# A change to a kernel

A Trainium2 kernel in raw Bass. Each change is traced through the code before it is run; then its result is given, and at the end why.

## The inputs

From the reference program:

~~~python
kernel_name = 'mk_conv_preact_d1_conv_nchw384_f7a290'
_drawn_inputs = setup_inputs
def setup_inputs(seed: int = 0):
    np.random.seed(seed)
    _w = jnp.asarray
    def _rec_inputs():
        import jax
        import jax.numpy as jnp
        _gk = jax.random.key(seed)
        x = 7.572e-06 + 1 * jax.random.normal(jax.random.fold_in(_gk, 1), (32, 384, 28, 28), jnp.float32)
        return x
    x = _rec_inputs()
    def _L0_conv_setup():
        import jax, jax.numpy as jnp
        import numpy as np
        B, C, H, W = (32, 384, 28, 28)
        E, HID, K = (4, 384, 2)
        key = jax.random.key(seed)
        ks = jax.random.split(key, 5)
        x = jax.random.normal(ks[0], (B, C, H, W), jnp.float32)
        gate_w = jax.random.normal(ks[1], (C, E), jnp.float32) * 0.02
        gate_b = jnp.zeros((E,), jnp.float32)
        w1 = jax.random.normal(ks[2], (E, HID, C), jnp.float32) * 0.02
        b1 = jnp.zeros((E, HID), jnp.float32)
        w2 = jax.random.normal(ks[3], (E, C, HID), jnp.float32) * 0.02
        b2 = jnp.zeros((E, C), jnp.float32)
        return {'x': x, 'gate_w': gate_w, 'gate_b': gate_b, 'w1': w1, 'b1': b1, 'w2': w2, 'b2': b2}
    _L0_conv_all = _L0_conv_setup()
    _L0_conv_in = {k: v for k, v in _L0_conv_all.items() if k in ('gate_w', 'gate_b', 'w1', 'b1', 'w2', 'b2', )}
    del _L0_conv_all
    return {
        "x": x,
        "L0_conv_gate_w": _L0_conv_in["gate_w"],
        "L0_conv_gate_b": _L0_conv_in["gate_b"],
        "L0_conv_w1": _L0_conv_in["w1"],
        "L0_conv_b1": _L0_conv_in["b1"],
        "L0_conv_w2": _L0_conv_in["w2"],
        "L0_conv_b2": _L0_conv_in["b2"],
    }
def setup_inputs(seed=0):
    import zlib
    import numpy as np
    out = dict(_drawn_inputs(seed))
    spreads = {'L0_conv_gate_b': (0.0, 0.1), 'L0_conv_b1': (0.0, 0.1), 'L0_conv_b2': (0.0, 0.1)}
    factors = {}
    for name, (base, spread) in spreads.items():
        noise = np.random.default_rng([zlib.crc32(name.encode()), seed]).standard_normal(out[name].shape)
        drawn = base * np.exp(spread * noise) if base else spread * noise
        out[name] = jnp.asarray(drawn.astype(out[name].dtype))
    for name, factor in factors.items():
        out[name] = (out[name] * factor).astype(out[name].dtype)
    return out
~~~

## The kernel

This version passes the check below. Parts that the changes do not touch are left out, as marked.

~~~python
import concourse.bass as bass
from concourse import mybir
from contextlib import ExitStack
B, C, PIX = 32, 384, 784
E, HID = 4, 384
P = 128
NJ = C // P
NK = HID // P
HALVES = 2
HALF = PIX // HALVES
T = 512
TILES = B * PIX // T
SLOTS = 3
GROUPS_PER_32 = 8
GN_EPS = 1e-5
QUART = PIX // 4
GJ = -(-QUART // 32)
ROWS = E + 1
UNITS = TILES * E
CHUNKS = UNITS * NK
TILE_CHUNKS = E * NK
ZB = 4
RING = 2 * NK
HIDS = 3
EARLY = 5
WARM = 9
SCAN_LINKS = 35
LEAD = 26
def pieces(t):
    parts, at = [], T * t
    while at < T * (t + 1):
        b, lo = divmod(at, PIX)
        n = min(PIX - lo, T * (t + 1) - at)
        parts.append((b, lo, n, at - T * t))
        at += n
    return parts
PIECES = [len(pieces(t)) for t in range(TILES)]
def parts_to(t):
    return sum(PIECES[:t + 1])
def slot_parts(t):
    return sum(PIECES[t % 2:t + 1:2])
def first_tile(n):
    return n * PIX // T
def last_tile(n):
    return ((n + 1) * PIX - 1) // T
def conv_moe(nc, x, gate_w, gate_b, w1, b1, w2, b2, out):
    f32, f32r, i32 = mybir.dt.float32, mybir.dt.float32r, mybir.dt.int32
    ALU, ACT, AX = mybir.AluOpType, mybir.ActivationFunctionType, mybir.AxisListType
# ... lines 49 to 51 left out
    with ctx:
        def sb(name, shape, dt=f32):
            return ctx.enter_context(nc.sbuf_tensor(name, shape, dt))
        def pb(name, shape):
            return ctx.enter_context(nc.psum_tensor(name, shape, f32))
        def sem(name):
            return ctx.enter_context(nc.semaphore(name))
# ... lines 59 to 67 left out
        gw_pad = sb("gw_pad", [P, NJ, 32])
        gb = sb("gb", [P, E])
# ... lines 70 to 75 left out
        w_in = sb("w_in", [P, 3, NJ * HID])
        slab = NJ * HID
        def slab_of(tile, i):
            return tile[:, i * slab:(i + 1) * slab]
# ... lines 80 to 82 left out
        w1_in = [slab_of(rows_flat, 0), slab_of(rows_flat, 1), slab_of(res_flat, 0), w_in[:, 0]]
        w2_in = [res_flat[:, NJ * T:NJ * T + slab], slab_of(hid_flat, 0), w_in[:, 1], w_in[:, 2]]
        early = rows[:, 1, 0:EARLY]
        st6 = sb("st6", [P, NJ * HALVES, 6])
        st = sb("st", [P, 2, 32])
        stT = sb("stT", [P, 2, GROUPS_PER_32, 4])
        pad = sb("pad", [1, 1])
# ... lines 90 to 98 left out
        norm = sb("norm", [P, 2, 32])
        lg_rows = sb("lg_rows", [P, GJ * 32])
        lg_pix = sb("lg_pix", [P, GJ, 32])
        lg = sb("lg", [P, GJ, E])
        lg_max = sb("lg_max", [P, GJ])
        ex = sb("ex", [P, GJ, E])
        ssum = sb("ssum", [P, GJ])
        score = sb("score", [P, GJ, E])
        pair_hi = sb("pair_hi", [P, GJ, 2])
        pair_lo = sb("pair_lo", [P, GJ, 2])
        top1 = sb("top1", [P, GJ])
        top2 = sb("top2", [P, GJ])
        mid = sb("mid", [P, 2, GJ])
        gap = sb("gap", [P, GJ])
        zexp = sb("zexp", [P, GJ])
        den = sb("den", [P, GJ])
        w_second = sb("w_second", [P, GJ])
        wpix = sb("wpix", [P, GJ, 32])
        wrow = sb("wrow", [P, GJ * 32])
        wtmp = sb("wtmp", [P, GJ, E])
        order = sb("order", [P, GJ, E])
        pick = sb("pick", [P, GJ, E])
        pick_max = sb("pick_max", [P, GJ])
        onehot = sb("onehot", [P, 2, GJ, E])
        rest = sb("rest", [P, GJ, E])
# ... lines 124 to 126 left out
        present = sb("present", [P, 2 * E])
# ... lines 128 to 133 left out
        g_ps = pb("g_ps", [P, 512])
        rows_dram = nc.dram_tensor("rows_dram", (32, B * PIX), f32).ap()
# ... lines 136 to 157 left out
        wrow_ready = sem("wrow_ready")
        rows_written = sem("rows_written")
# ... lines 160 to 162 left out
        gap_ready = sem("gap_ready")
        gexp_ready = sem("gexp_ready")
# ... lines 165 to 172 left out
                self.gate_ready = sem(pre + "gate_ready")
                self.gate_copied = sem(pre + "gate_copied")
                self.logit_ready = sem(pre + "logit_ready")
                self.exp_ready = sem(pre + "exp_ready")
                self.cnt_ready = sem(pre + "cnt_ready")
                self.cnt_summed = sem(pre + "cnt_summed")
        main = Sems("")
        scan = Sems("scan_")
        scan_step = sem("scan_step")
        scan_free = sem("scan_free")
        def half(h):
            return slice(h * HALF, (h + 1) * HALF)
        def load_x(sp, s, b, q, h):
            sp.dma_start(x_raw[:, q, :, half(h)], x_v[b][:, :, half(h)]).then_inc(s.x_loaded[q][h], 16)
        class Links:
            def __init__(self, eng, s, base):
                self.eng, self.s, self.base, self.n = eng, s, base, 0
            def inc(self, ins):
                self.n += 1
                ins.then_inc(self.s, 1)
            def wait(self):
                self.eng.wait_ge(self.s, self.base + self.n)
            def link(self, ins):
                self.inc(ins)
                self.wait()
        def stats(dve, s, loads, q, h, lk):
            dve.wait_ge(s.x_loaded[q][h], loads * 16)
            for j in range(NJ):
                ins = nc.vector.bn_stats(st6[:, HALVES * j + h], x_raw[:, q, j, half(h)])
            lk.inc(ins)
        def group_stats(dve, s, n, lk):
            lk.wait()
            nc.vector.memset(pad[:, :], 0.0)
            lk.link(nc.vector.bn_aggr(st[:, :, 0], st6[:, :, :].rearrange("p a b -> p (a b)")))
            lk.link(nc.vector.transpose(stT[:, :, :, :].rearrange("p a g f -> p (a g f)"),
                                        st[:, :, :].rearrange("p a b -> p (a b)")))
            lk.link(nc.vector.tensor_reduce(gsum[:, :], stT[:, 0], AX.X, ALU.add))
            lk.link(nc.vector.tensor_scalar(gmean[:, :], gsum[:, :], 0.25, None, ALU.mult))
            lk.link(nc.vector.tensor_tensor(dev[:, :, :], stT[:, 0],
                                            gmean[:, :].unsqueeze(2).to_broadcast([P, GROUPS_PER_32, 4]),
                                            ALU.subtract))
            lk.link(nc.vector.tensor_tensor(dev2[:, :, :], dev[:, :, :], dev[:, :, :], ALU.mult))
            lk.link(nc.vector.tensor_tensor(dev[:, :, :], dev2[:, :, :], stT[:, 1], ALU.add))
            lk.link(nc.vector.tensor_reduce(gvar[:, :], dev[:, :, :], AX.X, ALU.add))
            nc.vector.tensor_scalar(gvar_eps[:, :], gvar[:, :], 0.25, GN_EPS, ALU.mult,
                                    ALU.add).then_inc(s.var_ready, 1)
# ... lines 219 to 221 left out
        def norm_columns(dve, s, n, lk):
            lk.inc(nc.vector.tensor_copy(back[:, 0], gmean[:, :].unsqueeze(2).to_broadcast([P, GROUPS_PER_32, 4])))
            dve.wait_ge(s.rstd_ready, n + 1)
            lk.link(nc.vector.tensor_copy(back[:, 1], rstd[:, :].unsqueeze(2).to_broadcast([P, GROUPS_PER_32, 4])))
            lk.link(nc.vector.transpose(norm[:, :, :].rearrange("p a b -> p (a b)"),
                                        back[:, :, :, :].rearrange("p a g f -> p (a g f)")))
        def normalise(dve, s, n, q, lo, hi):
            xs = x_raw[:, q, :, lo:hi]
            nc.vector.tensor_scalar(xs, xs, norm[:, 0, 0:1], norm[:, 1, 0:1],
                                    ALU.subtract, ALU.mult).then_inc(s.xn_ready, 1)
        def split_x_hi(act, t, i):
            b, lo, n, at = pieces(t)[i]
            act.wait_ge(main.xn_ready, HALVES * b + (1 if lo + n <= HALF or t == 0 else 2))
            if t >= 2:
                act.wait_ge(z_ready, TILE_CHUNKS * (t - 1))
            nc.scalar.copy(x_hi[:, t % 2, :, at:at + n], x_raw[:, b % SLOTS, :, lo:lo + n]).then_inc(
                main.xhi_ready, 1)
        def split_x_lo(dve, t, i):
            b, lo, n, at = pieces(t)[i]
            dve.wait_ge(main.xhi_ready, parts_to(t - 1) + i + 1)
            nc.vector.tensor_tensor(x_lo[:, t % 2, :, at:at + n], x_raw[:, b % SLOTS, :, lo:lo + n],
                                    x_hi[:, t % 2, :, at:at + n].bitcast(f32), ALU.subtract).then_inc(
                main.xlo_ready, 1)
        def gate_product(pe, s, n, q):
            pe.wait_ge(s.xn_ready, HALVES * (n + 1))
            for j in range(NJ):
                for g in range(4):
                    ins = nc.tensor.matmul(g_ps[32 * g:32 * (g + 1), 0:QUART], gw_pad[:, j],
                                           x_raw[:, q, j, g * QUART:(g + 1) * QUART],
                                           start=(j == 0), stop=(j == NJ - 1), tile_position=(0, 32 * g))
            ins.then_inc(s.gate_ready, 1)
        def gate_copy(act, s, n):
            act.wait_ge(s.gate_ready, n + 1)
            nc.scalar.copy(lg_rows[:, 0:QUART], g_ps[:, 0:QUART]).then_inc(s.gate_copied, 1)
        def over_experts(ap):
            return ap.unsqueeze(2).to_broadcast([P, GJ, E])
        def over_pixels(ap):
            return ap.unsqueeze(1).to_broadcast([P, GJ, E])
        def gate_logits(dve, s, n, lk):
            dve.wait_ge(s.gate_copied, n + 1)
            lk.link(nc.vector.transpose(lg_pix[:, :, :].rearrange("p c r -> p (c r)"), lg_rows[:, :]))
            lk.link(nc.vector.tensor_tensor(lg[:, :, :], lg_pix[:, :, 0:E], over_pixels(gb[:, :]), ALU.add))
            lk.link(nc.vector.tensor_reduce(lg_max[:, :], lg[:, :, :], AX.X, ALU.max))
            nc.vector.tensor_tensor(lg[:, :, :], lg[:, :, :], over_experts(lg_max[:, :]),
                                    ALU.subtract).then_inc(s.logit_ready, 1)
        def gate_exp(act, s, n):
            act.wait_ge(s.logit_ready, n + 1)
            nc.scalar.activation(ex[:, :, :], lg[:, :, :], ACT.Exp).then_inc(s.exp_ready, 1)
        def gate_top2(dve, s, n, lk):
            dve.wait_ge(s.exp_ready, n + 1)
            lk.link(nc.vector.tensor_reduce(ssum[:, :], ex[:, :, :], AX.X, ALU.add))
            lk.link(nc.vector.reciprocal(lg_max[:, :], ssum[:, :]))
            lk.link(nc.vector.tensor_tensor(score[:, :, :], ex[:, :, :], over_experts(lg_max[:, :]), ALU.mult))
            lk.inc(nc.vector.tensor_tensor(pair_hi[:, :, :], score[:, :, 0:2], score[:, :, 2:4], ALU.max))
            lk.link(nc.vector.tensor_tensor(pair_lo[:, :, :], score[:, :, 0:2], score[:, :, 2:4], ALU.min))
            lk.inc(nc.vector.tensor_tensor(top1[:, :], pair_hi[:, :, 0], pair_hi[:, :, 1], ALU.max))
            lk.inc(nc.vector.tensor_tensor(mid[:, 0], pair_hi[:, :, 0], pair_hi[:, :, 1], ALU.min))
            lk.link(nc.vector.tensor_tensor(mid[:, 1], pair_lo[:, :, 0], pair_lo[:, :, 1], ALU.max))
            lk.link(nc.vector.tensor_tensor(top2[:, :], mid[:, 0], mid[:, 1], ALU.max))
        def gate_gap(dve):
            nc.vector.tensor_tensor(gap[:, :], top2[:, :], top1[:, :], ALU.subtract).then_inc(gap_ready, 1)
        def gate_gap_exp(act, n):
            act.wait_ge(gap_ready, n + 1)
            nc.scalar.activation(zexp[:, :], gap[:, :], ACT.Exp).then_inc(gexp_ready, 1)
        def gate_weights(dve, n, lk):
            dve.wait_ge(gexp_ready, n + 1)
            lk.link(nc.vector.tensor_scalar(den[:, :], zexp[:, :], 1.0, None, ALU.add))
            lk.link(nc.vector.reciprocal(wpix[:, :, E], den[:, :]))
            lk.link(nc.vector.tensor_tensor(w_second[:, :], zexp[:, :], wpix[:, :, E], ALU.mult))
        def gate_coefs(lk, ready):
            lk.inc(nc.vector.tensor_tensor(wpix[:, :, 0:E], over_pixels(present[:, 0:E]),
                                           over_experts(wpix[:, :, E]), ALU.mult))
            lk.link(nc.vector.tensor_tensor(wtmp[:, :, :], over_pixels(present[:, E:2 * E]),
                                            over_experts(w_second[:, :]), ALU.mult))
            lk.link(nc.vector.tensor_tensor(wpix[:, :, 0:E], wpix[:, :, 0:E], wtmp[:, :, :], ALU.add))
            nc.vector.transpose(wrow[:, :], wpix[:, :, :].rearrange("p c r -> p (c r)")).then_inc(ready, 1)
        def count_picks(dve, lk):
            for rank, (sc, top) in enumerate(((score, top1), (rest, top2))):
                lk.link(nc.vector.tensor_tensor(pick[:, :, :], sc[:, :, :], over_experts(top[:, :]), ALU.is_equal))
                lk.link(nc.vector.tensor_tensor(pick[:, :, :], pick[:, :, :], order[:, :, :], ALU.mult))
                lk.link(nc.vector.tensor_reduce(pick_max[:, :], pick[:, :, :], AX.X, ALU.max))
                lk.link(nc.vector.scalar_tensor_tensor(onehot[:, rank], pick[:, :, :], 0.5,
                                                       over_experts(pick_max[:, :]), ALU.max, ALU.is_equal))
                if rank == 0:
                    lk.link(nc.vector.scalar_tensor_tensor(
                        rest[:, :, :], onehot[:, 0], -2.0, score[:, :, :], ALU.mult, ALU.add))
        def add_picks(dve, picks):
            return nc.vector.tensor_reduce(picks, onehot[:, :, :, :].rearrange("p r c e -> p r e c"), AX.X, ALU.add)
        def sum_counts(pe, s):
            pe.wait_ge(s.cnt_ready, 1)
            nc.tensor.matmul(g_ps[:, 0:2 * E], ones[:, :], cnt[:, :, :].rearrange("p r e -> p (r e)"),
                             start=True, stop=True).then_inc(s.cnt_summed, 1)
# ... lines 314 to 316 left out
        def weight_lo(dve, which, e):
            src, hi, lo, ready = ((w1_in, w1_hi, w1_lo, w1lo_ready), (w2_in, w2_hi, w2_lo, w2lo_ready))[which]
            dve.wait_ge(whi_ready[which], e + 1)
            nc.vector.tensor_tensor(lo[:, e].rearrange("p j d -> p (j d)"), src[e],
                                    hi[:, e].rearrange("p j d -> p (j d)").bitcast(f32),
                                    ALU.subtract).then_inc(ready, 1)
        def mm1_early(pe, u, chunks, terms, counts=False):
            for i, term in enumerate(terms):
                if term == "hl":
                    pe.wait_ge(main.xlo_ready, 1)
                if term == "lh":
                    pe.wait_ge(w1lo_ready, u + 1)
                if term == "hh":
                    pe.wait_ge(main.xhi_ready, 1)
                    pe.wait_ge(whi_ready[0], u + 1)
                for k in chunks:
                    q = NK * u + k
                    if i == 0 and q >= ZB:
                        pe.wait_ge(early_done, q - ZB + 1)
                    ks = slice(k * P, (k + 1) * P)
                    for j in range(NJ):
                        w = (w1_hi, w1_lo)[term[0] == "l"][:, u, j, ks]
                        x = (x_hi, x_lo)[term[1] == "l"][:, 0, j]
                        ins = nc.tensor.matmul(z_ps[:, q % ZB], w, x, start=(i == 0 and j == 0),
                                               stop=(i == 2 and j == NJ - 1))
                    if counts and i == 0 and k == 0:
                        sum_counts(pe, main)
                    if i == 2:
                        ins.then_inc(z_ready, 1)
        def mm1(pe, u):
            t, e = divmod(u, E)
            if t == 0:
                pe.wait_ge(w1lo_ready, 1 + e)
            if e == 0:
                pe.wait_ge(main.xlo_ready, parts_to(t))
            for k in range(NK):
                q = NK * u + k
                if q < ZB + EARLY:
                    pe.wait_ge(early_done, q - ZB + 1)
                else:
                    pe.wait_ge(scaled, q - ZB + 1)
                z = z_ps[:, q % ZB]
                ks = slice(k * P, (k + 1) * P)
                for j in range(NJ):
                    hi, lo = x_hi[:, t % 2, j], x_lo[:, t % 2, j]
                    nc.tensor.matmul(z, w1_hi[:, e, j, ks], lo, start=(j == 0), stop=False)
                    nc.tensor.matmul(z, w1_lo[:, e, j, ks], hi, start=False, stop=False)
                    ins = nc.tensor.matmul(z, w1_hi[:, e, j, ks], hi, start=False, stop=(j == NJ - 1))
                ins.then_inc(z_ready, 1)
        def mm2(pe, u):
            t, e = divmod(u, E)
            tail = u == UNITS - 1
            if t == 0:
                pe.wait_ge(w2lo_ready, 1 + e)
            for k in range(NK):
                slot = (NK * u + k) % RING
                pe.wait_ge(hlo_ready, NK * u + k + 1)
                for m in range(NJ):
                    y = y_ps[:, m]
                    ms = slice(m * P, (m + 1) * P)
                    first, last = e == 0 and k == 0, e == E - 1 and k == NK - 1
                    if first and t:
                        pe.wait_ge(out_ready, t * NJ - NJ + m + 1)
                    nc.tensor.matmul(y, w2_hi[:, e, k, ms], h_lo[:, slot], start=first, stop=False)
                    nc.tensor.matmul(y, w2_lo[:, e, k, ms], h_hi[:, slot], start=False, stop=False)
                    ins = nc.tensor.matmul(y, w2_hi[:, e, k, ms], h_hi[:, slot], start=False, stop=last)
                    if tail and k == NK - 1:
                        ins.then_inc(tail_product, 1)
            if not tail:
                ins.then_inc(unit_done, 1)
# ... lines 387 to 416 left out
        def add_bias(dve, t, lk):
            dve.wait_ge(res_loaded[t % 2], slot_parts(t) * 16)
            for m in range(NJ):
                xs = res[:, t % 2, m]
                lk.inc(nc.vector.scalar_tensor_tensor(xs, rows[:, t % 2, E], bias_gap[:, m:m + 1], xs,
                                                      ALU.mult, ALU.add))
        def add_product(dve, t, lk):
# ... lines 424 to 426 left out
            for m in range(NJ):
# ... lines 428 to 430 left out
                nc.vector.scalar_tensor_tensor(xs, y_ps[:, m], bias01[:, 1, m:m + 1], xs,
                                               ALU.add, ALU.add).then_inc(out_ready, 1)
        def store(sp, t):
            sp.wait_ge(out_ready, NJ * (t + 1))
            for b, lo, n, at in pieces(t):
                sp.dma_start(out_v[b][:, :, lo:lo + n], res[:, t % 2, :, at:at + n]).then_inc(stored, 16)
        def load_res(sp, t):
            if t >= 2:
                sp.wait_ge(stored, 16 * parts_to(t - 2))
            for b, lo, n, at in pieces(t):
                sp.dma_start(res[:, t % 2, :, at:at + n], x_v[b][:, :, lo:lo + n]).then_inc(res_loaded[t % 2], 16)
        def rows_out(sp, n):
            sp.wait_ge(wrow_ready, n + 1)
            sp.dma_start(rows_dram[:, n * PIX:(n + 1) * PIX].rearrange("r (g i) -> g r i", g=4),
                         wrow[:, 0:QUART]).then_inc(rows_written, 16)
        def rows_in(sp, t):
            sp.wait_ge(rows_written, 16 * (pieces(t)[-1][0] + 1))
            if t >= 2:
                sp.wait_ge(scaled, TILE_CHUNKS * (t - 1))
            sp.dma_start(rows[:, t % 2], rows_dram[0:ROWS, T * t:T * (t + 1)].unsqueeze(0).to_broadcast(
                [P, ROWS, T])).then_inc(rows_loaded[t % 2], 16)
        def place_of(sp, n):
            before = n - SLOTS
            sp.wait_ge(main.xlo_ready, parts_to(last_tile(before) - 1) + 1)
            sp.wait_ge(main.gate_ready, before + 1)
        def preparing(q):
            for n in range(2, B):
                off = q - (TILE_CHUNKS * first_tile(n) - LEAD)
                if -8 <= off <= 15:
                    yield n, off
        block = ctx.enter_context(nc.Block())
        @block.vector
        def _(dve):
# ... lines 464 to 470 left out
            for e in range(E):
                ins = nc.vector.memset(order[:, :, e:e + 1], float(E - e))
            ins.then_inc(const_ready, 1)
            dve.wait_ge(const_ready, 1)
            nc.vector.memset(order[:, GJ - 1:GJ], 0.0).then_inc(const_ready, 1)
            dve.wait_ge(const_ready, 2)
            for g in range(4):
                for e in range(E):
                    ins = nc.vector.memset(order[32 * g:32 * g + QUART % 32, GJ - 1:GJ, e:e + 1], float(E - e))
            ins.then_inc(const_ready, 1)
            dve.wait_ge(const_ready, 3)
            for i in range(NJ * HALVES):
# ... lines 483 to 535 left out
            def biases(lk):
                for rank in range(2):
                    lk.inc(nc.vector.tensor_scalar(bias01[:, rank], b2_sb[:, 0], present[:, E * rank:E * rank + 1],
                                                   None, ALU.mult))
                for e in range(1, E):
                    lk.wait()
                    for rank in range(2):
                        lk.inc(nc.vector.scalar_tensor_tensor(
                            bias01[:, rank], b2_sb[:, e], present[:, E * rank + e:E * rank + e + 1],
                            bias01[:, rank], ALU.mult, ALU.add))
                lk.wait()
                lk.link(nc.vector.tensor_tensor(bias_gap[:, :], bias01[:, 0], bias01[:, 1], ALU.subtract))
            for q in range(CHUNKS):
# ... lines 549 to 577 left out
                if q == 9:
                    biases(lk)
                    add_bias(dve, 0, lk)
                for n, off in preparing(q):
                    if off == 0:
                        stats(dve, main, n // SLOTS + (n % SLOTS > 0), n % SLOTS, 0, lk)
                    if off == 1:
                        stats(dve, main, n // SLOTS + (n % SLOTS > 0), n % SLOTS, 1, lk)
                        group_stats(dve, main, n, lk)
                    if off == 3:
                        norm_columns(dve, main, n, lk)
                        normalise(dve, main, n, n % SLOTS, 0, HALF)
                    if off == 4:
                        normalise(dve, main, n, n % SLOTS, HALF, PIX)
                    if off == 10:
                        gate_logits(dve, main, n, lk)
                    if off == 11:
                        gate_top2(dve, main, n, lk)
                        gate_gap(dve)
                    if off == 13:
                        gate_weights(dve, n, lk)
                        gate_coefs(lk, wrow_ready)
                for i in range(2):
                    if r == 2 + i and t and t < TILES - 1 and i < PIECES[t + 1]:
                        split_x_lo(dve, t + 1, i)
            add_product(dve, TILES - 1, lk)
        @block.scalar
        def _(act):
            def weight_hi(which, e):
                src, hi, loaded = ((w1_in, w1_hi, w1_loaded), (w2_in, w2_hi, w2_loaded))[which]
                act.wait_ge(loaded[e], 16)
                nc.scalar.copy(hi[:, e].rearrange("p j d -> p (j d)"), src[e]).then_inc(whi_ready[which], 1)
            weight_hi(0, 0)
            weight_hi(0, 1)
            split_x_hi(act, 0, 0)
            weight_hi(0, 2)
            gate_copy(act, main, 0)
            gate_exp(act, main, 0)
            weight_hi(0, 3)
            act.wait_ge(small_loaded, 48)
            gate_gap_exp(act, 0)
            weight_hi(1, 0)
            for q in range(3):
                relu_early(act, q)
            weight_hi(1, 1)
            weight_hi(1, 2)
            relu_early(act, 3)
            weight_hi(1, 3)
            relu_early(act, 4)
            split_x_hi(act, 1, 0)
            act.wait_ge(flag_ready, 1)
            flag = act.value_load(missing[0:1, 0:1], min_val=0, max_val=1)
            with act.If(flag > 0):
                with act.Fori(1, B) as b:
                    n = b - 1
                    gate_copy(act, scan, n)
                    gate_exp(act, scan, n)
            for q in range(CHUNKS):
                t, r = divmod(q, TILE_CHUNKS)
                split_h_hi(act, q)
                if q == 6:
                    split_x_hi(act, 1, 1)
                if q == 7:
                    gate_copy(act, main, 1)
                    gate_exp(act, main, 1)
                    gate_gap_exp(act, 1)
                for n, off in preparing(q):
                    if off == 9:
                        gate_copy(act, main, n)
                    if off == 10:
                        gate_exp(act, main, n)
                    if off == 12:
                        gate_gap_exp(act, n)
                for i in range(2):
                    if r == 1 + i and t and t < TILES - 1 and i < PIECES[t + 1]:
                        split_x_hi(act, t + 1, i)
        @block.gpsimd
        def _(pool):
            pool.wait_ge(const_ready, 1)
            inverse_std(pool, main, 0)
            pool.wait_ge(flag_ready, 1)
            flag = pool.value_load(missing[0:1, 0:1], min_val=0, max_val=1)
            with pool.If(flag > 0):
                with pool.Fori(1, B) as b:
                    inverse_std(pool, scan, b - 1)
            for n in range(1, B):
                inverse_std(pool, main, n)
        @block.sync
        def _(sp):
            for j in range(NJ):
                sp.dma_start(x_raw[:, 0, j], x_v[0][:, j]).then_inc(first_loaded[j], 16)
            sp.dma_start(w1_in[0], w1[:, 0]).then_inc(w1_loaded[0], 16)
            sp.dma_start(gw_in[:, :, :], gate_w.rearrange("(p j) e -> p j e", j=NJ)).then_inc(gw_loaded, 16)
            sp.dma_start(w1_in[1], w1[:, 1]).then_inc(w1_loaded[1], 16)
            sp.dma_start(gb[:, :], gate_b.unsqueeze(0).to_broadcast([P, E])).then_inc(small_loaded, 16)
            sp.dma_start(b1_sb[:, :, :], b1).then_inc(small_loaded, 16)
            sp.dma_start(w1_in[2], w1[:, 2]).then_inc(w1_loaded[2], 16)
            sp.dma_start(b2_sb[:, :, :], b2).then_inc(small_loaded, 16)
            sp.dma_start(w1_in[3], w1[:, 3]).then_inc(w1_loaded[3], 16)
            for e in range(E):
                sp.dma_start(w2_in[e], w2[:, e]).then_inc(w2_loaded[e], 16)
            for h in range(HALVES):
                load_x(sp, main, 1, 1, h)
            sp.wait_ge(flag_ready, 1)
            flag = sp.value_load(missing[0:1, 0:1], min_val=0, max_val=1)
            with sp.If(flag > 0):
                with sp.Fori(1, B) as b:
                    sp.wait_ge(scan_free, b)
                    for h in range(HALVES):
                        load_x(sp, scan, b, 2, h)
                sp.wait_ge(wrow_again, 1)
            rows_out(sp, 0)
            sp.wait_ge(w1lo_ready, 2)
            sp.wait_ge(rows_written, 16)
            row = rows_dram[0:1, 0:T].unsqueeze(0).to_broadcast([P, 1, T])
            sp.dma_start(rows[:, 0, 0:1], row).then_inc(first_row_loaded, 16)
            for lo, hi in ((1, 3), (3, ROWS)):
                some = rows_dram[lo:hi, 0:T].unsqueeze(0).to_broadcast([P, hi - lo, T])
                sp.dma_start(rows[:, 0, lo:hi], some).then_inc(rows_loaded[0], 16)
            sp.wait_ge(w1lo_ready, 3)
            load_res(sp, 0)
            for h in range(HALVES):
                load_x(sp, main, 2, 2, h)
            sp.wait_ge(w2lo_ready, 1)
            load_res(sp, 1)
            for q in range(CHUNKS):
                t, r = divmod(q, TILE_CHUNKS)
                if r == 2 and t == 0:
                    rows_out(sp, 1)
                    sp.wait_ge(scaled, EARLY)
                    rows_in(sp, 1)
                if r == 2 and t and t < TILES - 1:
                    rows_in(sp, t + 1)
                if r == 4 and t:
                    store(sp, t - 1)
                if r == 5 and t and t < TILES - 1:
                    load_res(sp, t + 1)
                for n, off in preparing(q):
                    if off == -6 and n > 2:
                        place_of(sp, n)
                        for h in range(HALVES):
                            load_x(sp, main, n, n % SLOTS, h)
                    if off == 13:
                        rows_out(sp, n)
            for m in range(NJ):
                sp.wait_ge(out_ready, NJ * (TILES - 1) + m + 1)
                sp.dma_start(out_v[B - 1][:, m, PIX - T:PIX], res[:, (TILES - 1) % 2, m]).then_inc(stored, 16)
            sp.wait_ge(stored, 16 * (parts_to(TILES - 2) + NJ))
        @block.tensor
        def _(pe):
            pe.wait_ge(gw_ready, 1)
            pe.wait_ge(main.var_ready, 1)
            for _ in range(WARM):
                nc.tensor.matmul(g_ps[:, 0:P], ones[:, :], ones[:, :], start=True, stop=True)
            gate_product(pe, main, 0, 0)
            mm1_early(pe, 0, range(NK), ("hh", "lh", "hl"))
            mm1_early(pe, 1, range(NK), ("hh", "hl", "lh"), counts=True)
            mm1_early(pe, 2, range(NK), ("hh", "hl", "lh"))
            pe.wait_ge(flag_ready, 1)
            flag = pe.value_load(missing[0:1, 0:1], min_val=0, max_val=1)
            with pe.If(flag > 0):
                with pe.Fori(1, B) as b:
                    gate_product(pe, scan, b - 1, 2)
                sum_counts(pe, scan)
            for u in range(UNITS):
                for n in range(2, B):
                    if NK * u == TILE_CHUNKS * first_tile(n) - LEAD + 8:
                        gate_product(pe, main, n, n % SLOTS)
                if 1 < u < UNITS - 1:
                    mm1(pe, u + 1)
                if u == 2:
                    gate_product(pe, main, 1, 1)
                mm2(pe, u)
def kernel(x, L0_conv_gate_w, L0_conv_gate_b, L0_conv_w1, L0_conv_b1, L0_conv_w2, L0_conv_b2):
    import numpy as np
    import concourse.bacc as bacc
    from concourse.bass_utils import run_bass_kernel_spmd
    w1 = np.asarray(L0_conv_w1).reshape(E, HID, P, NJ).transpose(2, 0, 3, 1)
    w2 = np.asarray(L0_conv_w2).reshape(E, P, NJ, NK, P).transpose(4, 0, 3, 2, 1).reshape(P, E, NK, C)
    b1 = np.asarray(L0_conv_b1).reshape(E, NK, P).transpose(2, 0, 1)
    b2 = np.asarray(L0_conv_b2).reshape(E, P, NJ).transpose(1, 0, 2)
    arrays = {"x": x, "gate_w": L0_conv_gate_w, "gate_b": L0_conv_gate_b, "w1": w1, "b1": b1, "w2": w2, "b2": b2}
    arrays = {f"in_{k}": np.ascontiguousarray(v) for k, v in arrays.items()}
    nc = bacc.Bacc("TRN2", target_bir_lowering=False, num_devices=1)
    args = [nc.dram_tensor(k, v.shape, mybir.dt.from_np(v.dtype), kind="ExternalInput").ap()
            for k, v in arrays.items()]
    out = nc.dram_tensor("out", arrays["in_x"].shape, mybir.dt.float32, kind="ExternalOutput").ap()
    conv_moe(nc, *args, out)
    r = run_bass_kernel_spmd(nc, [arrays], core_ids=[0])
    return r.results[0]["out"]
~~~

## The check

Each version is built for the chip and then run in the instruction-level simulator with its race detector on. The run must end, and the outputs must be finite and agree with the reference within bounds. A version can fail by a data race, a semaphore race, a deadlock, NaN or inf, wrong values, a read of memory that it has not written, or a refusal by the build. The simulator fills memory that was never written with NaN and refuses most reads of bytes that still belong to an earlier tile. The race detector takes semaphore waits and drains, with what follows from them, as order. Queue order serves between TensorE's matmuls and transposes, except in the row-tile case below; on another engine it does not order a compute instruction's write after an earlier compute instruction's read, whatever the distance. It also counts as data races, when nothing orders them, two engines on one PSUM bank and 32-partition quadrant, reads included; two matmuls from different row tiles of one tiling mode into one bank and quadrant; and two Pool instructions in which different Q7 cores both read or both write the same 16 partitions, the cores being counted from each operand's start partition. A wait on an engine's compute instruction covers its earlier compute instructions. Most reads of SBUF or PSUM bytes last written under another tensor's name are refused, padding included.

## Change 1, to the kernel above

~~~diff
--- before.py
+++ after.py
@@ -15,6 +15,7 @@
 GN_EPS = 1e-5
 QUART = PIX // 4
 GJ = -(-QUART // 32)
+PJ = 2 * GJ
 ROWS = E + 1
 UNITS = TILES * E
 CHUNKS = UNITS * NK
@@ -25,7 +26,6 @@
 EARLY = 5
 WARM = 9
 SCAN_LINKS = 35
-LEAD = 26
 def pieces(t):
     parts, at = [], T * t
     while at < T * (t + 1):
@@ -39,6 +39,8 @@
     return sum(PIECES[:t + 1])
 def slot_parts(t):
     return sum(PIECES[t % 2:t + 1:2])
+def gate_of(n):
+    return n if n < 2 else 1 + n // 2
 def first_tile(n):
     return n * PIX // T
 def last_tile(n):
@@ -83,6 +85,10 @@
         w1_in = [slab_of(rows_flat, 0), slab_of(rows_flat, 1), slab_of(res_flat, 0), w_in[:, 0]]
         w2_in = [res_flat[:, NJ * T:NJ * T + slab], slab_of(hid_flat, 0), w_in[:, 1], w_in[:, 2]]
         early = rows[:, 1, 0:EARLY]
+        def pair_of(half):
+            return w_in[:, half // 2, (half % 2) * PJ * 32:(half % 2 + 1) * PJ * 32]
+        lg_rows2, wrow2 = pair_of(0), pair_of(1)
+        lg_pix2, wpix2 = [pair_of(i).rearrange("p (c r) -> p c r", r=32) for i in (2, 3)]
         st6 = sb("st6", [P, NJ * HALVES, 6])
         st = sb("st", [P, 2, 32])
         stT = sb("stT", [P, 2, GROUPS_PER_32, 4])
@@ -99,23 +105,22 @@
         norm = sb("norm", [P, 2, 32])
         lg_rows = sb("lg_rows", [P, GJ * 32])
         lg_pix = sb("lg_pix", [P, GJ, 32])
-        lg = sb("lg", [P, GJ, E])
-        lg_max = sb("lg_max", [P, GJ])
-        ex = sb("ex", [P, GJ, E])
-        ssum = sb("ssum", [P, GJ])
-        score = sb("score", [P, GJ, E])
-        pair_hi = sb("pair_hi", [P, GJ, 2])
-        pair_lo = sb("pair_lo", [P, GJ, 2])
-        top1 = sb("top1", [P, GJ])
-        top2 = sb("top2", [P, GJ])
-        mid = sb("mid", [P, 2, GJ])
-        gap = sb("gap", [P, GJ])
-        zexp = sb("zexp", [P, GJ])
-        den = sb("den", [P, GJ])
-        w_second = sb("w_second", [P, GJ])
+        lg = sb("lg", [P, PJ, E])
+        lg_max = sb("lg_max", [P, PJ])
+        ex = sb("ex", [P, PJ, E])
+        ssum = sb("ssum", [P, PJ])
+        score = sb("score", [P, PJ, E])
+        pair_hi = sb("pair_hi", [P, PJ, 2])
+        pair_lo = sb("pair_lo", [P, PJ, 2])
+        top1 = sb("top1", [P, PJ])
+        top2 = sb("top2", [P, PJ])
+        mid = sb("mid", [P, 2, PJ])
+        gap = sb("gap", [P, PJ])
+        zexp = sb("zexp", [P, PJ])
+        den = sb("den", [P, PJ])
+        w_second = sb("w_second", [P, PJ])
         wpix = sb("wpix", [P, GJ, 32])
         wrow = sb("wrow", [P, GJ * 32])
-        wtmp = sb("wtmp", [P, GJ, E])
         order = sb("order", [P, GJ, E])
         pick = sb("pick", [P, GJ, E])
         pick_max = sb("pick_max", [P, GJ])
@@ -242,69 +247,77 @@
             nc.vector.tensor_tensor(x_lo[:, t % 2, :, at:at + n], x_raw[:, b % SLOTS, :, lo:lo + n],
                                     x_hi[:, t % 2, :, at:at + n].bitcast(f32), ALU.subtract).then_inc(
                 main.xlo_ready, 1)
-        def gate_product(pe, s, n, q):
+        def gate_product(pe, s, n, q, at=0):
             pe.wait_ge(s.xn_ready, HALVES * (n + 1))
             for j in range(NJ):
                 for g in range(4):
-                    ins = nc.tensor.matmul(g_ps[32 * g:32 * (g + 1), 0:QUART], gw_pad[:, j],
+                    ins = nc.tensor.matmul(g_ps[32 * g:32 * (g + 1), at:at + QUART], gw_pad[:, j],
                                            x_raw[:, q, j, g * QUART:(g + 1) * QUART],
                                            start=(j == 0), stop=(j == NJ - 1), tile_position=(0, 32 * g))
-            ins.then_inc(s.gate_ready, 1)
+            return ins
         def gate_copy(act, s, n):
             act.wait_ge(s.gate_ready, n + 1)
             nc.scalar.copy(lg_rows[:, 0:QUART], g_ps[:, 0:QUART]).then_inc(s.gate_copied, 1)
-        def over_experts(ap):
-            return ap.unsqueeze(2).to_broadcast([P, GJ, E])
-        def over_pixels(ap):
-            return ap.unsqueeze(1).to_broadcast([P, GJ, E])
-        def gate_logits(dve, s, n, lk):
+        def gate_copy_pair(act, i):
+            act.wait_ge(main.gate_ready, i + 1)
+            nc.scalar.copy(lg_rows2.rearrange("p (i w) -> p i w", i=2)[:, :, 0:QUART],
+                           g_ps[:, 0:2 * QUART].rearrange("p (i w) -> p i w", i=2)).then_inc(main.gate_copied, 1)
+        def over_experts(ap, c=GJ):
+            return ap.unsqueeze(2).to_broadcast([P, c, E])
+        def over_pixels(ap, c=GJ):
+            return ap.unsqueeze(1).to_broadcast([P, c, E])
+        def gate_logits(dve, s, n, lk, c=GJ):
             dve.wait_ge(s.gate_copied, n + 1)
-            lk.link(nc.vector.transpose(lg_pix[:, :, :].rearrange("p c r -> p (c r)"), lg_rows[:, :]))
-            lk.link(nc.vector.tensor_tensor(lg[:, :, :], lg_pix[:, :, 0:E], over_pixels(gb[:, :]), ALU.add))
-            lk.link(nc.vector.tensor_reduce(lg_max[:, :], lg[:, :, :], AX.X, ALU.max))
-            nc.vector.tensor_tensor(lg[:, :, :], lg[:, :, :], over_experts(lg_max[:, :]),
+            pix, src = (lg_pix2, lg_rows2) if c == PJ else (lg_pix[:, :, :], lg_rows[:, :])
+            lk.link(nc.vector.transpose(pix.rearrange("p c r -> p (c r)"), src))
+            lk.link(nc.vector.tensor_tensor(lg[:, 0:c], pix[:, :, 0:E], over_pixels(gb[:, :], c), ALU.add))
+            lk.link(nc.vector.tensor_reduce(lg_max[:, 0:c], lg[:, 0:c], AX.X, ALU.max))
+            nc.vector.tensor_tensor(lg[:, 0:c], lg[:, 0:c], over_experts(lg_max[:, 0:c], c),
                                     ALU.subtract).then_inc(s.logit_ready, 1)
-        def gate_exp(act, s, n):
+        def gate_exp(act, s, n, c=GJ):
             act.wait_ge(s.logit_ready, n + 1)
-            nc.scalar.activation(ex[:, :, :], lg[:, :, :], ACT.Exp).then_inc(s.exp_ready, 1)
-        def gate_top2(dve, s, n, lk):
+            nc.scalar.activation(ex[:, 0:c], lg[:, 0:c], ACT.Exp).then_inc(s.exp_ready, 1)
+        def gate_top2(dve, s, n, lk, c=GJ):
             dve.wait_ge(s.exp_ready, n + 1)
-            lk.link(nc.vector.tensor_reduce(ssum[:, :], ex[:, :, :], AX.X, ALU.add))
-            lk.link(nc.vector.reciprocal(lg_max[:, :], ssum[:, :]))
-            lk.link(nc.vector.tensor_tensor(score[:, :, :], ex[:, :, :], over_experts(lg_max[:, :]), ALU.mult))
-            lk.inc(nc.vector.tensor_tensor(pair_hi[:, :, :], score[:, :, 0:2], score[:, :, 2:4], ALU.max))
-            lk.link(nc.vector.tensor_tensor(pair_lo[:, :, :], score[:, :, 0:2], score[:, :, 2:4], ALU.min))
-            lk.inc(nc.vector.tensor_tensor(top1[:, :], pair_hi[:, :, 0], pair_hi[:, :, 1], ALU.max))
-            lk.inc(nc.vector.tensor_tensor(mid[:, 0], pair_hi[:, :, 0], pair_hi[:, :, 1], ALU.min))
-            lk.link(nc.vector.tensor_tensor(mid[:, 1], pair_lo[:, :, 0], pair_lo[:, :, 1], ALU.max))
-            lk.link(nc.vector.tensor_tensor(top2[:, :], mid[:, 0], mid[:, 1], ALU.max))
-        def gate_gap(dve):
-            nc.vector.tensor_tensor(gap[:, :], top2[:, :], top1[:, :], ALU.subtract).then_inc(gap_ready, 1)
-        def gate_gap_exp(act, n):
+            lk.link(nc.vector.tensor_reduce(ssum[:, 0:c], ex[:, 0:c], AX.X, ALU.add))
+            lk.link(nc.vector.reciprocal(lg_max[:, 0:c], ssum[:, 0:c]))
+            lk.link(nc.vector.tensor_tensor(score[:, 0:c], ex[:, 0:c], over_experts(lg_max[:, 0:c], c), ALU.mult))
+            lk.inc(nc.vector.tensor_tensor(pair_hi[:, 0:c], score[:, 0:c, 0:2], score[:, 0:c, 2:4], ALU.max))
+            lk.link(nc.vector.tensor_tensor(pair_lo[:, 0:c], score[:, 0:c, 0:2], score[:, 0:c, 2:4], ALU.min))
+            lk.inc(nc.vector.tensor_tensor(top1[:, 0:c], pair_hi[:, 0:c, 0], pair_hi[:, 0:c, 1], ALU.max))
+            lk.inc(nc.vector.tensor_tensor(mid[:, 0, 0:c], pair_hi[:, 0:c, 0], pair_hi[:, 0:c, 1], ALU.min))
+            lk.link(nc.vector.tensor_tensor(mid[:, 1, 0:c], pair_lo[:, 0:c, 0], pair_lo[:, 0:c, 1], ALU.max))
+            lk.link(nc.vector.tensor_tensor(top2[:, 0:c], mid[:, 0, 0:c], mid[:, 1, 0:c], ALU.max))
+        def gate_gap(dve, c=GJ):
+            nc.vector.tensor_tensor(gap[:, 0:c], top2[:, 0:c], top1[:, 0:c], ALU.subtract).then_inc(gap_ready, 1)
+        def gate_gap_exp(act, n, c=GJ):
             act.wait_ge(gap_ready, n + 1)
-            nc.scalar.activation(zexp[:, :], gap[:, :], ACT.Exp).then_inc(gexp_ready, 1)
-        def gate_weights(dve, n, lk):
+            nc.scalar.activation(zexp[:, 0:c], gap[:, 0:c], ACT.Exp).then_inc(gexp_ready, 1)
+        def gate_weights(dve, n, lk, c=GJ):
+            pix = wpix2 if c == PJ else wpix[:, :, :]
             dve.wait_ge(gexp_ready, n + 1)
-            lk.link(nc.vector.tensor_scalar(den[:, :], zexp[:, :], 1.0, None, ALU.add))
-            lk.link(nc.vector.reciprocal(wpix[:, :, E], den[:, :]))
-            lk.link(nc.vector.tensor_tensor(w_second[:, :], zexp[:, :], wpix[:, :, E], ALU.mult))
-        def gate_coefs(lk, ready):
-            lk.inc(nc.vector.tensor_tensor(wpix[:, :, 0:E], over_pixels(present[:, 0:E]),
-                                           over_experts(wpix[:, :, E]), ALU.mult))
-            lk.link(nc.vector.tensor_tensor(wtmp[:, :, :], over_pixels(present[:, E:2 * E]),
-                                            over_experts(w_second[:, :]), ALU.mult))
-            lk.link(nc.vector.tensor_tensor(wpix[:, :, 0:E], wpix[:, :, 0:E], wtmp[:, :, :], ALU.add))
-            nc.vector.transpose(wrow[:, :], wpix[:, :, :].rearrange("p c r -> p (c r)")).then_inc(ready, 1)
+            lk.link(nc.vector.tensor_scalar(den[:, 0:c], zexp[:, 0:c], 1.0, None, ALU.add))
+            lk.link(nc.vector.reciprocal(pix[:, :, E], den[:, 0:c]))
+            lk.link(nc.vector.tensor_tensor(w_second[:, 0:c], zexp[:, 0:c], pix[:, :, E], ALU.mult))
+        def gate_coefs(lk, ready, c=GJ):
+            pix, row = (wpix2, wrow2) if c == PJ else (wpix[:, :, :], wrow[:, :])
+            lk.inc(nc.vector.tensor_tensor(pix[:, :, 0:E], over_pixels(present[:, 0:E], c),
+                                           over_experts(pix[:, :, E], c), ALU.mult))
+            lk.link(nc.vector.tensor_tensor(lg[:, 0:c], over_pixels(present[:, E:2 * E], c),
+                                            over_experts(w_second[:, 0:c], c), ALU.mult))
+            lk.link(nc.vector.tensor_tensor(pix[:, :, 0:E], pix[:, :, 0:E], lg[:, 0:c], ALU.add))
+            nc.vector.transpose(row,
+                                pix.rearrange("p c r -> p (c r)")).then_inc(ready, 1)
         def count_picks(dve, lk):
             for rank, (sc, top) in enumerate(((score, top1), (rest, top2))):
-                lk.link(nc.vector.tensor_tensor(pick[:, :, :], sc[:, :, :], over_experts(top[:, :]), ALU.is_equal))
+                lk.link(nc.vector.tensor_tensor(pick[:, :, :], sc[:, 0:GJ], over_experts(top[:, 0:GJ]), ALU.is_equal))
                 lk.link(nc.vector.tensor_tensor(pick[:, :, :], pick[:, :, :], order[:, :, :], ALU.mult))
                 lk.link(nc.vector.tensor_reduce(pick_max[:, :], pick[:, :, :], AX.X, ALU.max))
                 lk.link(nc.vector.scalar_tensor_tensor(onehot[:, rank], pick[:, :, :], 0.5,
                                                        over_experts(pick_max[:, :]), ALU.max, ALU.is_equal))
                 if rank == 0:
                     lk.link(nc.vector.scalar_tensor_tensor(
-                        rest[:, :, :], onehot[:, 0], -2.0, score[:, :, :], ALU.mult, ALU.add))
+                        rest[:, :, :], onehot[:, 0], -2.0, score[:, 0:GJ], ALU.mult, ALU.add))
         def add_picks(dve, picks):
             return nc.vector.tensor_reduce(picks, onehot[:, :, :, :].rearrange("p r c e -> p r e c"), AX.X, ALU.add)
         def sum_counts(pe, s):
@@ -440,9 +453,10 @@
             for b, lo, n, at in pieces(t):
                 sp.dma_start(res[:, t % 2, :, at:at + n], x_v[b][:, :, lo:lo + n]).then_inc(res_loaded[t % 2], 16)
         def rows_out(sp, n):
-            sp.wait_ge(wrow_ready, n + 1)
+            sp.wait_ge(wrow_ready, gate_of(n) + 1)
+            row = wrow2[:, 32 * GJ * (n % 2):32 * GJ * (n % 2) + QUART] if n > 1 else wrow[:, 0:QUART]
             sp.dma_start(rows_dram[:, n * PIX:(n + 1) * PIX].rearrange("r (g i) -> g r i", g=4),
-                         wrow[:, 0:QUART]).then_inc(rows_written, 16)
+                         row).then_inc(rows_written, 16)
         def rows_in(sp, t):
             sp.wait_ge(rows_written, 16 * (pieces(t)[-1][0] + 1))
             if t >= 2:
@@ -452,12 +466,12 @@
         def place_of(sp, n):
             before = n - SLOTS
             sp.wait_ge(main.xlo_ready, parts_to(last_tile(before) - 1) + 1)
-            sp.wait_ge(main.gate_ready, before + 1)
+            sp.wait_ge(main.gate_ready, gate_of(before) + 1)
         def preparing(q):
-            for n in range(2, B):
-                off = q - (TILE_CHUNKS * first_tile(n) - LEAD)
-                if -8 <= off <= 15:
-                    yield n, off
+            for n in range(2, B, 2):
+                left = TILE_CHUNKS * first_tile(n) - q
+                if 1 <= left <= 36:
+                    yield n, left
         block = ctx.enter_context(nc.Block())
         @block.vector
         def _(dve):
@@ -578,25 +592,35 @@
                 if q == 9:
                     biases(lk)
                     add_bias(dve, 0, lk)
-                for n, off in preparing(q):
-                    if off == 0:
+                for n, left in preparing(q):
+                    if left == 26:
                         stats(dve, main, n // SLOTS + (n % SLOTS > 0), n % SLOTS, 0, lk)
-                    if off == 1:
+                    if left == 25:
                         stats(dve, main, n // SLOTS + (n % SLOTS > 0), n % SLOTS, 1, lk)
                         group_stats(dve, main, n, lk)
-                    if off == 3:
+                    if left == 23:
                         norm_columns(dve, main, n, lk)
                         normalise(dve, main, n, n % SLOTS, 0, HALF)
-                    if off == 4:
+                    if left == 22:
                         normalise(dve, main, n, n % SLOTS, HALF, PIX)
-                    if off == 10:
-                        gate_logits(dve, main, n, lk)
-                    if off == 11:
-                        gate_top2(dve, main, n, lk)
-                        gate_gap(dve)
-                    if off == 13:
-                        gate_weights(dve, n, lk)
-                        gate_coefs(lk, wrow_ready)
+                    if left == 17:
+                        stats(dve, main, (n + 1) // SLOTS + ((n + 1) % SLOTS > 0), (n + 1) % SLOTS, 0, lk)
+                    if left == 16:
+                        stats(dve, main, (n + 1) // SLOTS + ((n + 1) % SLOTS > 0), (n + 1) % SLOTS, 1, lk)
+                        group_stats(dve, main, n + 1, lk)
+                    if left == 14:
+                        norm_columns(dve, main, n + 1, lk)
+                        normalise(dve, main, n + 1, (n + 1) % SLOTS, 0, HALF)
+                    if left == 13:
+                        normalise(dve, main, n + 1, (n + 1) % SLOTS, HALF, PIX)
+                    if left == 7:
+                        gate_logits(dve, main, gate_of(n), lk, PJ)
+                    if left == 6:
+                        gate_top2(dve, main, gate_of(n), lk, PJ)
+                        gate_gap(dve, PJ)
+                    if left == 4:
+                        gate_weights(dve, gate_of(n), lk, PJ)
+                        gate_coefs(lk, wrow_ready, PJ)
                 for i in range(2):
                     if r == 2 + i and t and t < TILES - 1 and i < PIECES[t + 1]:
                         split_x_lo(dve, t + 1, i)
@@ -641,13 +665,13 @@
                     gate_copy(act, main, 1)
                     gate_exp(act, main, 1)
                     gate_gap_exp(act, 1)
-                for n, off in preparing(q):
-                    if off == 9:
-                        gate_copy(act, main, n)
-                    if off == 10:
-                        gate_exp(act, main, n)
-                    if off == 12:
-                        gate_gap_exp(act, n)
+                for n, left in preparing(q):
+                    if left == 8:
+                        gate_copy_pair(act, gate_of(n))
+                    if left == 7:
+                        gate_exp(act, main, gate_of(n), PJ)
+                    if left == 5:
+                        gate_gap_exp(act, gate_of(n), PJ)
                 for i in range(2):
                     if r == 1 + i and t and t < TILES - 1 and i < PIECES[t + 1]:
                         split_x_hi(act, t + 1, i)
@@ -706,19 +730,24 @@
                     rows_out(sp, 1)
                     sp.wait_ge(scaled, EARLY)
                     rows_in(sp, 1)
-                if r == 2 and t and t < TILES - 1:
-                    rows_in(sp, t + 1)
                 if r == 4 and t:
                     store(sp, t - 1)
                 if r == 5 and t and t < TILES - 1:
                     load_res(sp, t + 1)
-                for n, off in preparing(q):
-                    if off == -6 and n > 2:
+                for n, left in preparing(q):
+                    if left == 32 and n > 2:
                         place_of(sp, n)
                         for h in range(HALVES):
                             load_x(sp, main, n, n % SLOTS, h)
-                    if off == 13:
+                    if left == 20:
+                        place_of(sp, n + 1)
+                        for h in range(HALVES):
+                            load_x(sp, main, n + 1, (n + 1) % SLOTS, h)
+                    if left == 4:
                         rows_out(sp, n)
+                        rows_out(sp, n + 1)
+                if r == 9 and t and t < TILES - 1:
+                    rows_in(sp, t + 1)
             for m in range(NJ):
                 sp.wait_ge(out_ready, NJ * (TILES - 1) + m + 1)
                 sp.dma_start(out_v[B - 1][:, m, PIX - T:PIX], res[:, (TILES - 1) % 2, m]).then_inc(stored, 16)
@@ -729,7 +758,7 @@
             pe.wait_ge(main.var_ready, 1)
             for _ in range(WARM):
                 nc.tensor.matmul(g_ps[:, 0:P], ones[:, :], ones[:, :], start=True, stop=True)
-            gate_product(pe, main, 0, 0)
+            gate_product(pe, main, 0, 0).then_inc(main.gate_ready, 1)
             mm1_early(pe, 0, range(NK), ("hh", "lh", "hl"))
             mm1_early(pe, 1, range(NK), ("hh", "hl", "lh"), counts=True)
             mm1_early(pe, 2, range(NK), ("hh", "hl", "lh"))
@@ -737,16 +766,17 @@
             flag = pe.value_load(missing[0:1, 0:1], min_val=0, max_val=1)
             with pe.If(flag > 0):
                 with pe.Fori(1, B) as b:
-                    gate_product(pe, scan, b - 1, 2)
+                    gate_product(pe, scan, b - 1, 2).then_inc(scan.gate_ready, 1)
                 sum_counts(pe, scan)
             for u in range(UNITS):
-                for n in range(2, B):
-                    if NK * u == TILE_CHUNKS * first_tile(n) - LEAD + 8:
+                for n, left in preparing(NK * u):
+                    if left == 9:
                         gate_product(pe, main, n, n % SLOTS)
+                        gate_product(pe, main, n + 1, (n + 1) % SLOTS, QUART).then_inc(main.gate_ready, 1)
                 if 1 < u < UNITS - 1:
                     mm1(pe, u + 1)
                 if u == 2:
-                    gate_product(pe, main, 1, 1)
+                    gate_product(pe, main, 1, 1).then_inc(main.gate_ready, 1)
                 mm2(pe, u)
 def kernel(x, L0_conv_gate_w, L0_conv_gate_b, L0_conv_w1, L0_conv_b1, L0_conv_w2, L0_conv_b2):
     import numpy as np
~~~

### Trace

1. The diff, hunk by hunk.
- `PJ = 2 * GJ` = 14 is added and `LEAD` removed.
- `gate_of(n)` is added: images 0 and 1 have their own gate index, later images one per pair.
- `pair_of` puts `lg_rows2`, `wrow2` in `w_in[:, 0]` and `lg_pix2`, `wpix2` in `w_in[:, 1]`.
- The gate scratch grows from 7 to 14 columns; `wtmp` is removed and `lg` takes its place.
- `gate_product` gains column `at` of `g_ps` and returns its last matmul. `gate_copy_pair` is added; the gate helpers gain `c`.
- `rows_out` and `place_of` use `gate_of`; `preparing` yields even n with `left`.
- The Vector, Scalar, sync and Tensor loops move to pair offsets. `rows_in(t + 1)` moves from r == 2 to r == 9, after two adjacent `rows_out`.

2. Sizes. QUART = 196, GJ = 7, PJ * 32 = 448. Each `w_in` slab has 1152 floats, so the halves 0:448 and 448:896 fit. `g_ps[:, 0:392]` is 1568 bytes, inside one 2 KiB bank. The rearranges split 448 into 2 × 224 and 392 into 2 × 196. These are ordinary operands for the engines that use them. Scratch growth is a few hundred bytes per partition.

3. Are the `w_in` bytes free, and written before they are read? The slabs held `w1_in[3]` and `w2_in[2]`. For pair 2, `first_tile(2)` = 3, so the product comes at chunk 27, u = 9. By then the Tensor queue has waited `w1lo_ready` 4 and, in `mm2`, `w2lo_ready` 3, after both weight reads. `gate_copy_pair` waits for `gate_ready` 3, and the Vector transpose then waits for `gate_copied` 3. The unwritten columns 196:224 of each half, and columns 5:32 of `wpix2`, hold weights under the name `w_in`: finite, and `rows_in` reads only rows 0:5. Closed.

4. Do two products share `g_ps` safely? Image n fills columns 0:196 with its whole j loop; image n+1 then starts at 196. The PSUM page of the Trainium skill says a first matmul clears bits over the bank and quadrant, not data. Image n's sums are already complete, so they survive. The Scalar copy waits for the increment on the second product. The next pair's product waits for `xn_ready` increments issued after the Vector engine consumed the previous copy. No bank conflict appears.

5. Do image loads meet their slots? At n = 2, image 3 is loaded at left 20, q = 16, after `xlo_ready` 2 and `gate_ready` 1. At n = 4 (f = 6), image 4 is loaded at q = 40 and image 5 at q = 52. `place_of(5)` needs tile 4's first low split, at q = 38, and `gate_ready` 3. At n = 30 (f = 45), image 31 is loaded at q = 520; it needs tile 44's first split at q = 518, and its statistics start at 523. Load counts hold: image 3 is load 1 of slot 0, image 4 load 2 of slot 1.

6. Is `norm` overwritten too early, now that image n+1 is normalised before image n's gate? Image n finishes normalising at left 22; `norm` is rewritten at left 14. In between, `group_stats` for n+1 waits on later Vector instructions through `lk`, which covers the earlier reads. `lg` as scratch for `gate_coefs` is written after `exp_ready` and `gexp_ready`, so the Scalar read of it is done. Closed.

7. Can the pair schedule lock? The product at chunk 12f - 9 needs image n+1 normalised at 12f - 13; `mm1` has already issued chunks through 12f - 7. Copy, logits, exponent, top-2, gap and weights come at left 8, 7, 7, 6, 5 and 4, in the order of their waits. `rows_out` follows at left 4 (r = 8) and `rows_in(f)` at r = 9. `scale` is left out, so its lead over q is not visible; HIDS = 3 suggests a short one. No printed cycle appears.

8. Does each wait on `rows_written` mean what it did? For n = 2 at q = 32 the sync queue now issues:
`rows_out(sp, n)`
`rows_out(sp, n + 1)`
Both wait for `wrow_ready` 3 (`gate_of(2)` = `gate_of(3)` = 2), so the second adds no order after the first DMA. Both increment `rows_written` by 16. With images 0 and 1 complete the count is 32, and it can climb to 64 while both are in flight.

9. At q = 33 (t = 2, r = 9), `rows_in(sp, 3)` runs `sp.wait_ge(rows_written, 16 * (pieces(t)[-1][0] + 1))`. Tile 3 covers pixels 1536 to 2047, whose last piece is image 2, so the threshold is 48. Sixteen increments beyond 32 satisfy it, and they may come from image 2's DMA, image 3's, or a mixture. Is there something that settles which? The DMA page of the Trainium skill says completion is not FIFO per issuing engine, and that with two DMAs sharing a semaphore an earlier threshold can pass before the earlier one has landed. One queue therefore gives no order, and nothing between the lines waits for image 2 alone.

10. Did the old schedule have this? `rows_out(n)` was issued alone at left 13, and the next lesser wait, `rows_in(f)` at left 10, asked for 16 * (n + 1), the total of everything issued. Images 0 and 1 are likewise separated by `sp.wait_ge(rows_written, 16)`. The total was always exact.

11. A middle pair: n = 4, f = 6, tile 6 covers 3072 to 3583, ending in image 4. The wait is 80 while images 4 and 5 can bring the count to 96. The last: n = 30, f = 45, tile 45 ends at 23551 in image 30; the wait is 496 against 512. The ambiguity is in every pair. The read of `rows_dram` by `rows_in` is also unordered with image n's write as a consequence. The `stored` and `res_loaded` waits still ask for totals.

12. Weighing: `w_in` reuse, `g_ps` sharing and slot reuse close on printed waits. The one fault found is structural on the schedule: a wait for 48 that either of two concurrent DMAs can meet, first at tile 3. It is a semaphore race by definition; the DRAM data race is its consequence and the second candidate for the report. The forecast is failure by a semaphore race on `rows_written`.

Verdict before the run: it fails with a semaphore race (chance of passing: 7 in 100).

### Result

The version failed with a semaphore race.

~~~text
SemaphoreRace: SP (I-7433) waits for semaphore $132 rows_written >= 48, which can be met by SP (I-7429) (incremented it to 48) and also by SP (I-7431) (incremented it to 64): on hardware the wait may pass after either.
~~~

## Trying a fix

Step 9 found this fault: the wait for 48 is `rows_in(sp, 3)`, I-7429 is likely image 2's `rows_out` and I-7431 image 3's. The repair has to ask for 64, the pair's total; one changed threshold mends every pair and leaves both DMAs in flight.

~~~diff
--- before.py
+++ after.py
@@ -459,5 +459,5 @@
                          row).then_inc(rows_written, 16)
         def rows_in(sp, t):
-            sp.wait_ge(rows_written, 16 * (pieces(t)[-1][0] + 1))
+            sp.wait_ge(rows_written, 32 * (pieces(t)[-1][0] // 2 + 1))
             if t >= 2:
                 sp.wait_ge(scaled, TILE_CHUNKS * (t - 1))
~~~

Tiles ending in image 1 still ask for 32; those ending in 2 or 3 ask for 64, and the last pair for 512. Each equals everything issued by then, so no threshold is ambiguous or unreachable. The wait also covers both reads of `wrow2` before its next write. The left-out scaling code might need tile f before its weights at left 4, which would lock; that seems unlikely. Chance of passing: 86 in 100.

The patched version passed the check.

The run confirms that a threshold of 64 for pair 2, and each pair's total after it, cures the race without a deadlock; the patched version was not run on a chip. The forecast's lock was a guess at left-out lines, and the run did not meet it. `rows_in(sp, 3)` gives up overlap with image 3's DMA, which tile 3 does not read. Issuing `rows_out(sp, n + 1)` after `rows_in` is another place to mend, untried.

## Why change 1 failed

The rule comes from the message and from the Trainium skill's DMA page: when two DMAs in flight share a semaphore, a threshold below the total does not show that the earlier one has landed.

Before the change the same wait line was safe, because `rows_out(n)` went out alone and each `rows_in` asked for the total of everything issued.

A run on a chip could go wrong too (not tried): `rows_in` could read stale bytes of image 2 in `rows_dram`. That page reports such stale reads on trn2.

The trace in hindsight. Steps 8 and 9 decided it, and the message confirms them.

Step 7 is false in one detail. It lists "gap and weights" at left "5 and 4", but `gate_gap(dve, PJ)` stands under `left == 6`; at 5 comes `gate_gap_exp`. The finding does not depend on it.

Step 7 also rested on left-out `scale` and a guess from `HIDS`. The patched version keeps the `w_in` reuse, the shared `g_ps` and the new schedule, so its pass settles those doubts for the check. The DRAM race named in step 12 goes with the same repair.

To carry over. When a change puts two DMAs in flight on one semaphore, recheck every later threshold on it. With two such DMAs, the increment that a `>=` wait does not count must be ordered after that wait, or after the increments that the wait counts. Where neither holds, as here, either DMA can meet the smaller threshold; wait for the total, order the later DMA after the wait, or give each DMA its own semaphore.
